# A change to a kernel

A Trainium2 kernel in Tile for eight cores. Each change is traced through the code before it is run; then its result is given, and at the end why.

## The inputs

From the reference program:

~~~python
kernel_name = 'mk_decoder_preln_d1_seqx_r8_e365d6'
~~~

The reference program's inputs, by name, type and shape, before any split over the cores:

~~~text
x: bfloat16 [8, 128, 512]
ctx_4096: bfloat16 [8, 128, 512]
L0_attn_Wq: bfloat16 [512, 512]
L0_attn_Wk: bfloat16 [128, 512]
L0_attn_Wv: bfloat16 [128, 512]
L0_attn_Wo: bfloat16 [512, 512]
L0_xattn_Wq: bfloat16 [512, 4096]
L0_xattn_Wk: bfloat16 [512, 512]
L0_xattn_Wv: bfloat16 [512, 512]
L0_xattn_Wo: bfloat16 [4096, 512]
L0_ffn_gate_w: bfloat16 [512, 8]
L0_ffn_up_w: bfloat16 [512, 1024]
L0_ffn_down_w: bfloat16 [1024, 512]
L0_ffn_fc1_w: bfloat16 [512, 256]
L0_ffn_fc2_w: bfloat16 [256, 512]
L0_ffn_expert_w: bfloat16 [256, 256]
L0_ffn_ln_gamma: bfloat16 [512]
L0_ffn_ln_beta: bfloat16 [512]
~~~

## The kernel

This version passes the check below.

~~~python
import math
import numpy as np
import concourse.bass as bass
from concourse import mybir
from concourse.libnrt import PhysicalAddress, TRN2_NUM_CORES_PER_NODE, get_dma_mask_from_physical, logical_to_physical_core_id
BF = mybir.dt.bfloat16
F32 = mybir.dt.float32
ACTF = mybir.ActivationFunctionType
ALU = mybir.AluOpType
X = mybir.AxisListType.X
EngT = mybir.EngineType
ORDER = (
    "kbd1 q1a S0 PF10 M01 Ve M00 B01 PF11 X01 q1add B00 M02 Tq1 X00 PF13 M03 B02 Eq1@A PF12 X02 S10 S11 "
    "M10 T02 B03 M12 E02@A B10 T01 X03 M13 B12 T00 E01@A M11 B13 X12 T03 E00@D V01 X10 B11 E03@D T12 X11 "
    "T10 E12@D V02 X13 V03 E10@D V00 T11 N0 T13 E11@A V10 V12 E13@D Tc0 V11 V13 Ec0@A W N1 W0 Tc1 Ec1@D "
    "W1 "
)
XORDER = (
    "Q0 K Qe0@D Q1 Ke@A S00 Qe1@A S01 M00 S11 M01 Q2 X00 M11 X01 N00 S10 R M10 X11 T00 Q3 E00@D N01 X10 "
    "Vl N11 Qe2@A N10 S21 Ve@A S20 DT1 M21 T01 Qe3@A M20 X21 S31 S30 E01@D M30 X20 PV0 M31 Q4 X30 N21 Q5 "
    "N20 Oe0@A N30 X31 DT2 Y00 Qe5@D PV1 Qe4@A N31 S51 Oe1@A S50 M51 S40 DT3 S41 M50 Y10 X51 Y11 M40 PV2 "
    "X50 M41 Q6 N51 X40 N50 Q7 Qe6@A Oe2@D DT5 X41 N40 S61 PV3 M61 Qe7@A Y20 Oe3@A N41 S60 S71 X61 M60 "
    "Y30 DT4 M71 Y31 X60 PV5 N61 S70 Oe5@A N60 Y21 X71 M70 Y50 DT6 PV4 N71 Y01 Oe4@A T71 X70 Y40 E71@D "
    "Y41 N70 PV6 T70 Oe6@A Y51 E70@D PV7 Y60 Oe7@A Y61 Y70 Y71 "
)
CORES = ("core_a", "core_b", "hbm")
def input_shard_spec():
    return {"x": (CORES, None, None), "ctx_4096": (CORES, None, None)}
def _rope_tables(t_len, dh):
    theta, factor, hi, lo, orig = 500000.0, 32.0, 4.0, 1.0, 1024
    inv = 1.0 / theta ** (np.arange(0, dh, 2, dtype=np.float32) / dh)
    wavelen = 2.0 * math.pi / inv
    cut_lo, cut_hi = orig / hi, orig / lo
    scaled = np.where(wavelen > cut_hi, inv / factor, inv)
    smooth = (orig / wavelen - lo) / (hi - lo)
    smoothed = (1.0 - smooth) * scaled / factor + smooth * scaled
    medium = ~(wavelen < cut_hi) & ~(wavelen > cut_lo)
    inv = np.where(medium, smoothed, scaled).astype(np.float32)
    freqs = np.arange(t_len, dtype=np.float32)[:, None] * inv[None, :]
    c, s = np.cos(freqs), np.sin(freqs)
    return np.concatenate([c, c, -s, s], axis=1).astype(np.float32)
def _routes(node_id_4):
    phys = [logical_to_physical_core_id(g, node_id_4, trn_type="TRN2") for g in range(TRN2_NUM_CORES_PER_NODE)]
    return {p: (g % 8, phys[g - g % 8], get_dma_mask_from_physical(p, phys[g - g % 8])) for g, p in enumerate(phys)}
def kernel(tc, ins, outs):
    nc = tc.nc
    out = outs[0]
    P = 128
    x_d, c_d = ins["x"], ins["ctx_4096"]
    par = np.zeros((P, 2), np.float32)
    for p in range(P):
        par[p, (p // 16) % 2] = 1.0
    consts_np = np.concatenate([_rope_tables(P, 16), par], axis=1).astype(np.float32)
    consts_d = nc.inline_tensor(consts_np, name="rope_par")
    with (
        tc.sbuf_pool(name="w", bufs=1) as wp,
        tc.sbuf_pool(name="a", bufs=1) as ap,
        tc.sbuf_pool(name="r", bufs=3) as rp,
        tc.psum_pool(name="ps", bufs=1) as pp,
        tc.manual_schedule(engines={EngT.PE, EngT.Activation, EngT.DVE, EngT.Pool, EngT.SP}),
    ):
        bank = [0, 0]
        def psum(tag, shape, dt=F32):
            if tag == "A":
                tag = f"A{bank[0] % 4}"
                bank[0] += 1
            elif tag == "T":
                tag = "TU"[bank[1] % 2]
                bank[1] += 1
            elif tag == "T1":
                tag = "T"
            return pp.tile(shape, dt, name="ps" + tag, tag=tag, bufs=1)
        x_sb = ap.tile([P, 512], BF, name="x_sb")
        nc.sync.dma_start(out=x_sb[:], in_=x_d[0])
        kvT = wp.tile([P, 4, 256], BF, name="kvT")
        qT1 = wp.tile([P, 4, 512], BF, name="qT1")
        oT1 = wp.tile([P, 4, 512], BF, name="oT1")
        cT = ap.tile([P, 4, P], BF, name="cT")
        cst = wp.tile([P, 34], F32, name="cst")
        nc.sync.dma_start_transpose(out=kvT[:, :, 0:P], in_=ins["L0_attn_Wk"][:, :])
        for j in range(2):
            nc.sync.dma_start_transpose(out=qT1[:, :, 256 * j:256 * j + 256],
                                        in_=ins["L0_attn_Wq"][256 * j:256 * j + 256, :])
        nc.sync.dma_start_transpose(out=kvT[:, :, P:256], in_=ins["L0_attn_Wv"][:, :])
        nc.sync.dma_start_transpose(out=oT1[:], in_=ins["L0_attn_Wo"][:, :])
        nc.sync.dma_start_transpose(out=cT[:], in_=c_d[0])
        nc.gpsimd.dma_start(out=cst[:], in_=consts_d[:, :])
        wk2 = wp.tile([P, 4, 512], BF, name="wk2")
        wv2 = wp.tile([P, 4, 512], BF, name="wv2")
        nc.sync.dma_start(out=wk2[:], in_=ins["L0_xattn_Wk"].rearrange("(c p) e -> p c e", p=P))
        nc.sync.dma_start(out=wv2[:], in_=ins["L0_xattn_Wv"].rearrange("(c p) e -> p c e", p=P))
        wq2, wo2 = [], []
        wq2_v = ins["L0_xattn_Wq"].rearrange("(c p) (g n) -> p c g n", p=P, g=4)
        wo2_v = ins["L0_xattn_Wo"].rearrange("(g h p) o -> p g h o", p=P, g=4)
        def load_q(g):
            t = wp.tile([P, 4, 1024], BF, name=f"wq2_{g}")
            nc.sync.dma_start(out=t[:], in_=wq2_v[:, :, g, :])
            wq2.append(t)
        def load_o(g):
            t = wp.tile([P, 8, 512], BF, name=f"wo2_{g}")
            nc.sync.dma_start(out=t[:], in_=wo2_v[:, g])
            wo2.append(t)
        for g in range(4):
            load_q(g)
            if g < 2:
                load_o(g)
        def half(t, view, n):
            return [lambda h=h: nc.sync.dma_start(out=t[:, n * h:n * h + n], in_=view[:, n * h:n * h + n]) for h in range(2)]
        def whole(t, view):
            return lambda: nc.sync.dma_start(out=t[:], in_=view)
        wo2 += [wp.tile([P, 8, 512], BF, name=f"wo2_{g}") for g in (2, 3)]
        up = wp.tile([P, 4, 1024], BF, name="up")
        fc1 = wp.tile([P, 4, 256], BF, name="fc1")
        gate = wp.tile([P, 4, 8], BF, name="gate")
        expw = wp.tile([P, 2, 256], BF, name="expw")
        fc2 = wp.tile([P, 2, 512], BF, name="fc2")
        gam = wp.tile([P, 512], BF, name="gam")
        bet = wp.tile([P, 512], BF, name="bet")
        down = wp.tile([P, 8, 512], BF, name="down")
        o3 = half(wo2[3], wo2_v[:, 3], 4)
        u2 = half(up, ins["L0_ffn_up_w"].rearrange("(c p) n -> p c n", p=P), 2)
        d2 = half(down, ins["L0_ffn_down_w"].rearrange("(c p) n -> p c n", p=P), 4)
        later = [half(wo2[2], wo2_v[:, 2], 4), [o3[0]], [o3[1]], [u2[0]], [u2[1]],
                 [whole(fc1, ins["L0_ffn_fc1_w"].rearrange("(c p) n -> p c n", p=P)),
                  whole(gate, ins["L0_ffn_gate_w"].rearrange("(c p) n -> p c n", p=P)),
                  whole(expw, ins["L0_ffn_expert_w"].rearrange("(c p) n -> p c n", p=P)),
                  whole(fc2, ins["L0_ffn_fc2_w"].rearrange("(c p) n -> p c n", p=P)),
                  whole(bet, ins["L0_ffn_ln_beta"][:].partition_broadcast(P)),
                  whole(gam, ins["L0_ffn_ln_gamma"][:].partition_broadcast(P)), *d2]]
        nc.scalar.preload_act_table_set("natural_log_exp_and_others")
        ident = wp.tile([P, P], BF, name="ident")
        nc.gpsimd.memset(ident[:], 0.0)
        nc.gpsimd.affine_select(out=ident[:], in_=ident[:], compare_op=ALU.not_equal, fill=1.0,
                                base=0, pattern=[[-1, P]], channel_multiplier=1)
        nident = wp.tile([P, P], BF, name="nident")
        nc.gpsimd.memset(nident[:], 0.0)
        nc.gpsimd.affine_select(out=nident[:], in_=nident[:], compare_op=ALU.not_equal, fill=-1.0,
                                base=0, pattern=[[-1, P]], channel_multiplier=1)
        mask = wp.tile([P, P], BF, name="mask")
        nc.gpsimd.memset(mask[:], 0.0)
        nc.gpsimd.affine_select(out=mask[:], in_=mask[:], compare_op=ALU.is_ge, fill=-1e30,
                                base=0, pattern=[[-1, P]], channel_multiplier=1)
        zero = wp.tile([P, 512], BF, name="zero")
        nc.vector.memset(zero[:], 0.0)
        eps = wp.tile([P, 1], F32, name="eps")
        nc.vector.memset(eps[:], 1e-5)
        vaug = ap.tile([P, 8, 17], BF, name="vaug")
        nc.gpsimd.memset(vaug[:], 1.0)
        mm = nc.tensor.matmul
        vcopy, scopy = nc.vector.tensor_copy, nc.scalar.copy
        def transposes(tag, src, n=4):
            pt = psum(tag, [P, n, P], BF)
            for c in range(n):
                nc.tensor.transpose(pt[:, c, :], src[:, c * P:(c + 1) * P], ident[:])
            return pt
        wps = [None]
        def warm(n, tag="Y"):
            if n:
                w = psum(tag, [P, 512])
                for _ in range(n):
                    mm(w[:], zero[:, 0:P], zero[:], start=True, stop=True)
        def stats(srcs):
            st = rp.tile([P, len(srcs), 6], F32, name="st", tag=f"st{len(srcs)}")
            mv = rp.tile([P, 2], F32, name="mv", tag="mv")
            for i, s in enumerate(srcs):
                nc.vector.bn_stats(out=st[:, i, :], in_=s)
            nc.vector.bn_aggr(out=mv[:], in_=st[:])
            return mv
        def rstd(mv, bias):
            rs = rp.tile([P, 1], F32, name="rs", tag="rs")
            nc.scalar.activation(out=rs[:], in_=mv[:, 1:2], func=ACTF.Ln, bias=bias, scale=1.0)
            nc.scalar.activation(out=rs[:], in_=rs[:], func=ACTF.Exp, scale=-0.5)
            return rs
        def shift(out, src, mv, rs=None):
            if rs is None:
                nc.vector.tensor_scalar(out=out, in0=src, scalar1=mv[:, 0:1], scalar2=None, op0=ALU.subtract)
            else:
                nc.vector.tensor_scalar(out=out, in0=src, scalar1=mv[:, 0:1], scalar2=rs[:],
                                        op0=ALU.subtract, op1=ALU.mult)
        warm(7)
        mv = stats([x_sb[:]])
        xn = ap.tile([P, 512], BF, name="x1_n")
        shift(xn[:], x_sb[:], mv)
        xnT = ap.tile([P, 4, P], BF, name="x1_T")
        pth = [transposes("T", xn[:, 256 * h:256 * h + 256], n=2) for h in range(2)]
        rs = rstd(mv, eps[:])
        tab = ap.tile([P, 32], F32, name="tab")
        nc.vector.tensor_scalar(out=tab[:], in0=cst[:, 0:32], scalar1=rs[:], scalar2=None, op0=ALU.mult)
        vcopy(out=xnT[:, 0:2], in_=pth[0][:])
        scopy(out=xnT[:, 2:4], in_=pth[1][:])
        sps = {}
        def prefill(r, p):
            s = sps[r, p] = psum((f"A{p}", ("O", "Y", "A0", "A1")[p])[r], [P, 4, P])
            mm(s[:], ident[:], mask[:].unsqueeze(1).to_broadcast([P, 4, P]), start=True, stop=True)
        prefill(0, 0)
        k_ps = psum("T", [P, P])
        for c in range(4):
            mm(k_ps[:], xnT[:, c, :], kvT[:, c, 0:P], start=c == 0, stop=c == 3)
        q_ps = []
        for j in range(2):
            q_ps.append(psum("YO"[j], [P, 256]))
            for c in range(4):
                mm(q_ps[j][:], xnT[:, c, :], qT1[:, c, 256 * j:256 * j + 256], start=c == 0, stop=c == 3)
            if j == 0:
                prefill(0, 1)
        prefill(0, 2)
        prefill(0, 3)
        def rope(src, nh, name, expand=False):
            a = ap.tile([P, nh, 16], BF, name=name + "_a")
            b = ap.tile([P, nh, 2, 8], BF, name=name + "_b")
            o = None if expand else ap.tile([P, nh, 16], BF, name=name + "_r")
            v3 = src.rearrange("p (h d) -> p h d", d=16)
            v4 = src.rearrange("p (h u d) -> p h u d", u=2, d=8)
            def do_b():
                nc.vector.tensor_tensor(
                    out=b[:], in0=v4[:, :, ::-1, :],
                    in1=tab[:, 16:32].rearrange("p (u d) -> p u d", u=2).unsqueeze(1).to_broadcast([P, nh, 2, 8]), op=ALU.mult)
            def do_a():
                nc.vector.tensor_tensor(out=a[:], in0=v3, in1=tab[:, 0:16].unsqueeze(1).to_broadcast([P, nh, 16]),
                                        op=ALU.mult)
            def add():
                nc.vector.tensor_tensor(out=o[:].rearrange("p h d -> p (h d)"), in0=a[:].rearrange("p h d -> p (h d)"),
                                        in1=b[:].rearrange("p h u d -> p (h u d)"), op=ALU.add)
            return ((a, b) if expand else o), do_b, do_a, add
        kadd, kb_, ka_, _ = rope(k_ps[:], 8, "k", expand=True)
        q0r, q0b, q0a, q0add = rope(q_ps[0][:], 16, "q0")
        kb_(), ka_(), q0b()
        kexp = ap.tile([P, 8, 4, 16], BF, name="kexp")
        nc.vector.tensor_tensor(out=kexp[:], in0=kadd[0][:].unsqueeze(2).to_broadcast([P, 8, 4, 16]),
                                in1=kadd[1][:].rearrange("p h u d -> p h (u d)").unsqueeze(2).to_broadcast([P, 8, 4, 16]), op=ALU.add)
        kexp = kexp[:].rearrange("p g r d -> p (g r d)")
        kpt = psum("T", [P, 4, P], BF)
        for c in range(4):
            nc.tensor.transpose(kpt[:, c, :], kexp[:, c * P:(c + 1) * P], ident[:])
        kbd = ap.tile([P, 2, 4, P], BF, name="kbd")
        def kbd_ev(h):
            for u in range(2):
                nc.scalar.activation(out=kbd[:, u, 2 * h:2 * h + 2], in_=kpt[:, 2 * h:2 * h + 2], func=ACTF.Copy,
                                     scale=cst[:, 32 + u:33 + u])
        kbd_ev(0)
        q1r, q1b, q1a, q1add = rope(q_ps[1][:], 16, "q1")
        q0a(), q0add()
        q1b()
        qT = ap.tile([P, 4, P], BF, name="qT")
        def q_T(h, copy):
            pt = transposes("T", [q0r, q1r][h][:].rearrange("p h d -> p (h d)"), n=2)
            copy(out=qT[:, 2 * h:2 * h + 2], in_=pt[:])
        q_T(0, vcopy)
        def scores(r, ps):
            for cc in range(2):
                c = 2 * r + cc
                for p in ps:
                    sl = slice(32 * p, 32 * p + 32)
                    mm(sps[r, p][:, 2 * cc:2 * cc + 2, :], qT[sl, c, :], kbd[sl, :, c, :],
                       start=False, stop=True, skip_group_check=True)
        kT2 = ap.tile([P, 4, 256], BF, name="kT2")
        v2 = ap.tile([P, 2, 512], BF, name="v2")
        def k_mm(hT):
            kp = psum("A", [P, 4, P])
            for g in range(4):
                for c in range(4):
                    mm(kp[:, g, :], wk2[:, c, g * P:(g + 1) * P], hT[:, c, :], start=c == 0, stop=c == 3)
            return kp
        def k_ev(j, kp, copy):
            copy(out=kT2[:, :, j * P:(j + 1) * P], in_=kp[:])
        def v_mm(hT):
            vp = psum("A", [P, 512])
            for c in range(4):
                mm(vp[:], hT[:, c, :], wv2[:, c, :], start=c == 0, stop=c == 3)
            return vp
        def v_ev(j, vp, copy):
            copy(out=v2[:, j, :], in_=vp[:])
        ctxn = ap.tile([P, 512], BF, name="ctxn")
        ctxT = ap.tile([P, 4, P], BF, name="ctxT")
        ctxps = [None, None]
        prs, prTs, mxs = {}, {}, {}
        v_ps = psum("Y", [P, P])
        for c in range(4):
            mm(v_ps[:], xnT[:, c, :], kvT[:, c, P:256], start=c == 0, stop=c == 3)
        tps = {}
        def ring_T(key, src, n):
            tps[key] = transposes("T", src, n)
        def op(name, eng=None):
            copy = scopy if eng == "A" else vcopy
            kind, arg = name[0], name[1:]
            r, p = (int(arg[0]), int(arg[1])) if len(arg) == 2 and arg.isdigit() else (None, None)
            if name == "q1a":
                q1a()
            elif name == "q1add":
                q1add()
            elif name == "kbd1":
                kbd_ev(1)
            elif name == "Ve":
                nc.scalar.activation(out=vaug[:, :, 0:16], in_=v_ps[:].rearrange("p (g d) -> p g d", g=8),
                                     func=ACTF.Copy, scale=rs[:])
            elif name == "Tq1":
                ring_T("q1", q1r[:].rearrange("p h d -> p (h d)"), 2)
            elif name == "Eq1":
                copy(out=qT[:, 2:4], in_=tps["q1"][:])
            elif name[:2] == "PF":
                prefill(1, int(name[3]))
            elif name == "S0":
                scores(0, range(4))
            elif kind == "S":
                scores(1, (2 * p, 2 * p + 1))
            elif name[:2] == "Tc":
                ring_T(name, ctxn[:, 256 * int(name[2]):256 * int(name[2]) + 256], 2)
            elif name[:2] == "Ec":
                h = int(name[2])
                copy(out=ctxT[:, 2 * h:2 * h + 2], in_=tps["Tc" + name[2]][:])
            elif kind == "M":
                mxs[r, p] = mx = rp.tile([P, 4], BF, name="mx", tag="mx", bufs=4)
                nc.vector.tensor_reduce(out=mx[:], in_=sps[r, p][:], axis=X, op=ALU.max)
            elif kind == "B":
                mm(sps[r, p][:], nident[:], mxs[r, p][:].unsqueeze(2).to_broadcast([P, 4, P]),
                   start=False, stop=True, skip_group_check=True)
            elif kind == "X":
                prs[r, p] = pr = rp.tile([P, 4, P], BF, name="pr", tag="pr", bufs=4)
                nc.scalar.activation(out=pr[:], in_=sps[r, p][:], func=ACTF.Exp, scale=0.25)
            elif kind == "T":
                ring_T((r, p), prs[r, p][:].rearrange("p h k -> p (h k)"), 4)
            elif kind == "E":
                prTs[r, p] = prT = rp.tile([P, 4, P], BF, name="prT", tag="prT", bufs=4)
                copy(out=prT[:], in_=tps[r, p][:])
            elif kind == "V":
                if ctxps[r] is None:
                    ctxps[r] = psum(f"A{2 + r}", [P, 16, 17])
                for j in range(4):
                    hl = 8 * (j // 2) + 2 * p + j % 2
                    mm(ctxps[r][:, hl, :], prTs[r, p][:, j, :], vaug[:, (16 * r + hl) // 4, :], start=True, stop=True)
            elif kind == "N":
                r = int(arg)
                rec = rp.tile([P, 16], F32, name="rec", tag="rec")
                nc.vector.reciprocal(out=rec[:], in_=ctxps[r][:, :, 16])
                nc.vector.tensor_tensor(out=ctxn[:, 256 * r:256 * r + 256].rearrange("p (h d) -> p h d", d=16),
                                        in0=ctxps[r][:, :, 0:16], in1=rec[:].unsqueeze(2).to_broadcast([P, 16, 16]),
                                        op=ALU.mult)
            elif name == "W":
                for h in range(2):
                    mm(x2_ps[h][:], ident[:], x_sb[:, 256 * h:256 * h + 256], start=True, stop=False)
            elif kind == "W":
                for h in range(2):
                    for c in range(2 * int(arg), 2 * int(arg) + 2):
                        mm(x2_ps[h][:], ctxT[:, c, :], oT1[:, c, 256 * h:256 * h + 256], start=False, stop=c == 3)
        x2_ps = None
        for name in ORDER.split():
            if name == "W":
                x2_ps = [psum(t, [P, 256]) for t in "OY"]
            op(*name.split("@"))
        bank[0] = 0
        kp, vp = k_mm(cT), v_mm(cT)
        mv = stats([x2_ps[0][:], x2_ps[1][:]])
        rs = rstd(mv, eps[:])
        nb = rp.tile([P, 1], F32, name="nb")
        xn = ap.tile([P, 512], BF, name="x2_n")
        x2T = ap.tile([P, 4, P], BF, name="x2_T")
        nc.vector.scalar_tensor_tensor(out=nb[:], in0=mv[:, 0:1], scalar=-1.0, in1=rs[:], op0=ALU.mult, op1=ALU.mult)
        shift(xn[:, 0:256], x2_ps[0][:], mv, rs)
        nc.scalar.activation(out=xn[:, 256:512], in_=x2_ps[1][:], func=ACTF.Identity, bias=nb[:], scale=rs[:])
        pt = transposes("T", xn[:, 0:256], n=2)
        vcopy(out=x2T[:, 0:2], in_=pt[:])
        pt = transposes("T", xn[:, 256:512], n=2)
        vcopy(out=x2T[:, 2:4], in_=pt[:])
        k_ev(0, kp, scopy)
        v_ev(0, vp, scopy)
        x2 = ap.tile([P, 512], F32, name="x2")
        for h in range(2):
            scopy(out=x2[:, 256 * h:256 * h + 256], in_=x2_ps[h][:])
        x2h = ap.tile([P, 512], BF, name="x2h")
        x2l = ap.tile([P, 512], BF, name="x2l")
        nc.gpsimd.tensor_copy(out=x2h[:], in_=x2[:])
        nc.gpsimd.tensor_tensor(out=x2l[:], in0=x2[:], in1=x2h[:], op=ALU.subtract)
        every = ap.tile([P, 2, 8, 256], BF, name="every")
        nc.gpsimd.memset(every[:], 0.0)
        scale = 1.0 / math.sqrt(128.0)
        qTb, Sp, Pr, Sm, Pn, PTs, oTs, opp = {}, {}, {}, {}, {}, {}, {}, {}
        NB = 8
        def xop(name, eng=None):
            copy = scopy if eng == "A" else vcopy
            kind = name.rstrip("0123456789")
            num = name[len(kind):]
            b = int(num[0]) if num else 0
            u = int(num[1]) if len(num) > 1 else 0
            if kind == "K":
                Sp["K"] = k_mm(x2T)
            elif kind == "Ke":
                k_ev(1, Sp["K"], copy)
            elif kind == "Vl":
                Sp["V"] = v_mm(x2T)
            elif kind == "Ve":
                v_ev(1, Sp["V"], copy)
            elif kind == "R":
                for h in range(2):
                    mm(y_ps[h][:], ident[:], x2h[:, 256 * h:256 * h + 256], start=True, stop=False)
                    mm(y_ps[h][:], ident[:], x2l[:, 256 * h:256 * h + 256], start=False, stop=False)
            elif kind == "Q":
                qp = Sp["Q", b] = psum("A", [P, 4, P])
                for j in range(4):
                    col = (b % 2) * 512 + j * P
                    for c in range(4):
                        mm(qp[:, j, :], wq2[b // 2][:, c, col:col + P], x2T[:, c, :], start=c == 0, stop=c == 3)
            elif kind == "Qe":
                qTb[b] = rp.tile([P, 4, P], BF, name="qTb", tag="qTb", bufs=NB)
                if eng == "A":
                    nc.scalar.activation(out=qTb[b][:], in_=Sp["Q", b][:], func=ACTF.Copy, scale=scale)
                else:
                    nc.vector.tensor_scalar(out=qTb[b][:], in0=Sp["Q", b][:], scalar1=scale, scalar2=None, op0=ALU.mult)
            elif kind == "S":
                sp = Sp[b, u] = psum("A", [P, 2, 256])
                for j in range(2):
                    mm(sp[:, j, :], qTb[b][:, 2 * u + j, :], kT2[:, b // 2, :], start=True, stop=True)
            elif kind == "M":
                nm = mxs[b, u] = rp.tile([P, 2], F32, name="nm", tag="nm", bufs=6)
                nc.vector.tensor_reduce(out=nm[:], in_=Sp[b, u][:], axis=X, op=ALU.max, negate=True)
            elif kind == "X":
                pr = Pr[b, u] = rp.tile([P, 2, 256], BF, name="pr2", tag="pr2", bufs=6)
                sm = Sm[b, u] = rp.tile([P, 2], F32, name="sm", tag="sm", bufs=6)
                for j in range(2):
                    nc.scalar.activation(out=pr[:, j, :], in_=Sp[b, u][:, j, :], func=ACTF.Exp, bias=mxs[b, u][:, j:j + 1],
                                         accum_out=sm[:, j:j + 1])
            elif kind == "N":
                rc = rp.tile([P, 2], F32, name="rc", tag="rc", bufs=6)
                nc.vector.reciprocal(out=rc[:], in_=Sm[b, u][:])
                if b not in Pn:
                    Pn[b] = rp.tile([P, 4, 256], BF, name="pn", tag="pn", bufs=4)
                pn = Pn[b, u] = Pn[b][:, 2 * u:2 * u + 2]
                for j in range(2):
                    nc.vector.tensor_scalar(out=pn[:, j, :], in0=Pr[b, u][:, j, :], scalar1=rc[:, j:j + 1], scalar2=None,
                                            op0=ALU.mult)
            elif kind == "DT":
                pt = rp.tile([P, 8, P], BF, name="PTd", tag="PTd", bufs=4)
                nc.sync.dma_start_transpose(out=pt[:], in_=Pn[b][:].rearrange("p h k -> p (h k)"))
                PTs[b] = pt[:].rearrange("p (h c) t -> p c h t", c=2)
                for load in later.pop(0):
                    load()
            elif kind == "T":
                pt = PTs["p", b, u] = psum("A" if (b, u) == (NB - 1, 1) else "T1", [P, 2, 2, P], BF)
                for j in range(2):
                    for kc in range(2):
                        nc.tensor.transpose(pt[:, kc, j, :], Pn[b, u][:, j, kc * P:(kc + 1) * P], ident[:])
            elif kind == "E":
                if b not in PTs:
                    PTs[b] = rp.tile([P, 2, 4, P], BF, name="PT", tag="PT", bufs=2)
                copy(out=PTs[b][:, :, 2 * u:2 * u + 2, :], in_=PTs["p", b, u][:])
            elif kind == "PV":
                opp[b] = psum("O", [P, 4, P])
                g = b // 2
                for kc in range(2):
                    mm(opp[b][:], v2[:, kc, g * P:(g + 1) * P], PTs[b][:, kc], start=kc == 0, stop=kc == 1)
            elif kind == "Oe":
                oTs[b] = rp.tile([P, 4, P], BF, name="oT", tag="oT", bufs=NB)
                copy(out=oTs[b][:], in_=opp[b][:])
            elif kind == "Y":
                left_y.remove(name)
                last = [] if left_y else [2 * u + 1]
                for h in range(2):
                    for j in (2 * u, 2 * u + 1):
                        mm(y_ps[h][:], oTs[b][:, j, :], wo2[b // 2][:, (b % 2) * 4 + j, 256 * h:256 * h + 256], start=False,
                           stop=j in last)
        y_ps = [psum(t, [P, 256]) for t in "YU"]
        left_y = [n for n in XORDER.split() if n[0] == "Y"]
        bank[0] = 0
        for name in XORDER.split():
            xop(*name.split("@"))
        assert not later
        warm(4, "A")
        mv = stats([y_ps[0][:], y_ps[1][:]])
        nm3 = rp.tile([P, 1], F32, name="nm3")
        nc.vector.tensor_scalar(out=nm3[:], in0=mv[:, 0:1], scalar1=-1.0, scalar2=None, op0=ALU.mult)
        xn = ap.tile([P, 512], BF, name="x3_n")
        hT = ap.tile([P, 4, P], BF, name="x3_T")
        shift(xn[:, 0:256], y_ps[0][:], mv)
        nc.scalar.activation(out=xn[:, 256:512], in_=y_ps[1][:], func=ACTF.Identity, bias=nm3[:], scale=1.0)
        pt = transposes("T1", xn[:, 0:256], n=2)
        vcopy(out=hT[:, 0:2], in_=pt[:])
        pt = transposes("O", xn[:, 256:512], n=2)
        vcopy(out=hT[:, 2:4], in_=pt[:])
        x3 = ap.tile([P, 512], F32, name="x3")
        for h in range(2):
            scopy(out=x3[:, 256 * h:256 * h + 256], in_=y_ps[h][:])
        xb = ap.tile([P, 512], F32, name="xb")
        nc.gpsimd.tensor_tensor(out=xb[:], in0=x3[:], in1=bet[:], op=ALU.add)
        ve = ap.tile([P, 1], F32, name="ve")
        eps4 = ap.tile([P, 1], F32, name="eps4")
        nc.gpsimd.tensor_scalar(out=ve[:], in0=mv[:, 1:2], scalar1=1e-5, scalar2=None, op0=ALU.add)
        nc.gpsimd.tensor_tensor(out=eps4[:], in0=ve[:], in1=ve[:], op=ALU.mult)
        nc.gpsimd.tensor_scalar(out=eps4[:], in0=eps4[:], scalar1=1e-5, scalar2=None, op0=ALU.mult)
        hsq = ap.tile([P, 8, P], BF, name="hsq")
        hr = ap.tile([P, 8, P], BF, name="hr")
        def U(i0, n):
            u_ps = psum("A", [P, n, P])
            for k in range(n):
                i = i0 + k
                for c in range(4):
                    mm(u_ps[:, k, :], up[:, c, i * P:(i + 1) * P], hT[:, c, :], start=c == 0, stop=c == 3)
            nc.scalar.activation(out=hr[:, i0:i0 + n], in_=u_ps[:], func=ACTF.Relu)
        def square(i0, n):
            nc.vector.tensor_tensor(out=hsq[:, i0:i0 + n], in0=hr[:, i0:i0 + n], in1=hr[:, i0:i0 + n], op=ALU.mult)
        U(0, 4)
        xl = psum("A", [P, 2, P])
        for m in range(2):
            for c in range(4):
                mm(xl[:, m, :], fc1[:, c, m * P:(m + 1) * P], hT[:, c, :], start=c == 0, stop=c == 3)
        xlT = ap.tile([P, 2, P], BF, name="xlT")
        vcopy(out=xlT[:], in_=xl[:])
        lg = psum("T1", [P, 8])
        for c in range(4):
            mm(lg[:], hT[:, c, :], gate[:, c, :], start=c == 0, stop=c == 3)
        square(0, 4)
        m8 = rp.tile([P, 8], F32, name="m8")
        nc.vector.max(out=m8[:], in_=lg[:])
        sc = rp.tile([P, 1], F32, name="sc")
        nc.vector.tensor_tensor(out=sc[:], in0=m8[:, 0:1], in1=m8[:, 1:2], op=ALU.add)
        U(4, 2)
        U(6, 2)
        square(4, 2)
        ep = psum("O", [P, 256])
        for m in range(2):
            mm(ep[:], xlT[:, m, :], expw[:, m, :], start=m == 0, stop=m == 1)
        es = ap.tile([P, 256], BF, name="es")
        nc.vector.tensor_scalar(out=es[:], in0=ep[:], scalar1=sc[:], scalar2=None, op0=ALU.mult)
        square(6, 2)
        f_ps = [psum("A", [P, 256]) for _ in range(2)]
        def down_mm(h, ks):
            for i in ks:
                mm(f_ps[h][:], hsq[:, i, :], down[:, i, 256 * h:256 * h + 256], start=i == 0, stop=False)
        def fc2_mm(h):
            for m in range(2):
                mm(f_ps[h][:], eT[:, m, :], fc2[:, m, 256 * h:256 * h + 256], start=False, stop=m == 1)
        eT = ap.tile([P, 2, P], BF, name="eT")
        down_mm(0, range(4))
        down_mm(1, range(4))
        pt = transposes("T1", es[:], n=2)
        vcopy(out=eT[:], in_=pt[:])
        down_mm(0, range(4, 8))
        fc2_mm(0)
        down_mm(1, range(4, 8))
        fc2_mm(1)
        mv = stats([f_ps[0][:], f_ps[1][:]])
        rs = rstd(mv, eps4[:])
        za = ap.tile([P, 512], F32, name="za")
        fin = [ap.tile([P, 256], BF, name=f"fin{h}") for h in range(2)]
        for h in range(2):
            hs = slice(256 * h, 256 * h + 256)
            nc.vector.scalar_tensor_tensor(out=za[:, hs], in0=f_ps[h][:], scalar=mv[:, 0:1], in1=gam[:, hs],
                                           op0=ALU.subtract, op1=ALU.mult)
            nc.vector.scalar_tensor_tensor(out=fin[h][:], in0=za[:, hs], scalar=rs[:], in1=xb[:, hs], op0=ALU.mult, op1=ALU.add)
        pieces = [(h, slice(64 * k, 64 * k + 64)) for h in range(2) for k in range(2)]
        routes = [_routes(k) for k in range(2)]
        n_arms = TRN2_NUM_CORES_PER_NODE * (1 if routes[0] == routes[1] else 4)
        width = min(bin(m).count("1") for t in routes for _, _, m in t.values())
        with tc.collective(replica_groups=[list(range(8))], shared_outs=[every[:]], sems=4) as cc:
            for arm in tc.SwitchCoreId([EngT.Pool], n=n_arms):
                rank, dst, mask = routes[arm.node_id_4 & 1][arm.pa.phys]
                mask = sum(1 << e for e in [e for e in range(16) if mask >> e & 1][:width])
                if rank:
                    pa = PhysicalAddress.from_phys(dst, node_id=arm.node_id_4)
                    for i, (h, sl) in enumerate(pieces):
                        cc.remote_dma(every[sl, h, rank, :], fin[h][sl], remote_sem=cc.sems[i], pid=pa.pnc,
                                      routing_id=pa.rid, dma_engine_mask=mask)
                else:
                    cc.wait_entry_barrier(synchronizes=[every[:]])
                    for i, (h, sl) in enumerate(pieces):
                        cc.wait_inc(cc.sems[i], 7 * width, acquire=[every[sl, h]])
        for h in range(2):
            (nc.sync if h == 0 else nc.scalar).dma_start(out=out[0, :, 256 * h:256 * h + 256], in_=fin[h][:])
        for h, sl in pieces:
            nc.sync.dma_start(out=out[1:8, sl, 256 * h:256 * h + 256].rearrange("b t d -> t b d"), in_=every[sl, h, 1:8, :])
~~~

## The check

Each version is built for the chip and then run in the instruction-level simulator with its race detector on. The run must end, and the outputs must be finite and agree with the reference within bounds. A version can fail by a data race, a semaphore race, a deadlock, NaN or inf, wrong values, a read of memory that it has not written, or a refusal by the build. The simulator fills memory that was never written with NaN and refuses most reads of bytes that still belong to an earlier tile. Tile gives a tile its slot at its first write; tiles of one tag take their slots in the order in which the code first writes them, while other ready work may be reordered; a deadlock over slots is found when the kernel is built.

## Change 1, to the kernel above

~~~diff
--- before.py
+++ after.py
@@ -425,7 +425,7 @@
                     Pn[b] = rp.tile([P, 4, 256], BF, name="pn", tag="pn", bufs=4)
                 pn = Pn[b, u] = Pn[b][:, 2 * u:2 * u + 2]
                 for j in range(2):
-                    nc.vector.tensor_scalar(out=pn[:, j, :], in0=Pr[b, u][:, j, :], scalar1=rc[:, j:j + 1], scalar2=None,
+                    (nc.gpsimd if (b,u) in ((4,0),(5,1)) else nc.vector).tensor_scalar(out=pn[:, j, :], in0=Pr[b, u][:, j, :], scalar1=rc[:, j:j + 1], scalar2=None,
                                             op0=ALU.mult)
             elif kind == "DT":
                 pt = rp.tile([P, 8, P], BF, name="PTd", tag="PTd", bufs=4)
~~~

### Trace

1. There is one hunk, in `kind == "N"` of `xop`. The normalising `tensor_scalar` goes to `nc.gpsimd` for (4,0) and (5,1) and stays on `nc.vector` otherwise. Each affected name runs j = 0 and 1, so four instructions move. They touch `Pr` (tag pr2, 6 slots), `rc` (tag rc, 6) and `pn` (tag pn, 4). No PSUM tile, shape, index or pool size changes.

2. Are the operands legal for the new engine? `out=pn[:, j, :]` is a [128, 256] BF slice in SBUF, `in0=Pr[b, u][:, j, :]` is BF in SBUF, and `scalar1=rc[:, j:j + 1]` is F32 [128, 1] in SBUF. The Trainium skill bars GPSIMD from PSUM, and `rp` is an SBUF pool. The kernel already issues `nc.gpsimd.tensor_scalar` on F32 with an immediate, and a Pool `tensor_tensor` that mixes F32 and BF. A [P, 1] pointer scalar on this engine is new here; the Trainium skill does not say either way for GPSIMD. It is a small open risk.

3. Who writes the bytes read? `rc` comes from the DVE `reciprocal` in the same call; `Pr[5,1]` comes from `X51`, `Pr[4,0]` from `X40`, both on ACT. XORDER has `X51 Y11 M40 PV2 X50 M41 Q6 N51 X40 N50 ... DT5 X41 N40`, so both producers precede the readers. The reads now cross from DVE and ACT to Pool. These are tracked tiles, outside any critical section, so Tile places the semaphores, including reciprocal to Pool, which formerly stayed on DVE.

4. Pn slots. First writes run N00, N11, N21, N30, N51, N40, N61, N71, giving Pn 0, 1, 2, 3, 5, 4, 6, 7. Pn[5] takes Pn[0]'s slot, whose last reader is `T01` on PE, well before `PV0`. Pn[4] takes Pn[1]'s slot, read by `DT1`. Both Pool instructions happen to be the first writes of their tiles. Does N50 on DVE then take the slot first? N51 precedes N50 in the code, and the halves `2u:2u+2` are disjoint: N51 writes columns 2 to 3 and N50 writes 0 to 1. Neither overwrites the other.

5. Can DT5 read half a tile? `DT5` reads all of `Pn[5][:]`, so it depends on Pool's two writes and DVE's two. `DT4` likewise needs N40 on Pool and N41 on DVE. The SP queue merely waits longer. The `later` list has six entries for DT1, 2, 3, 5, 4, 6, unchanged. `PV5` and `PV4` depend on those DMAs.

6. Slot reuse of rc and pr2. The sequence of N is 00, 01, 11, 10, 21, 20, 30, 31, 51, 50, 40, 41, 61, 60, 71, 70. N51 is index 8 of 6 slots; if a later tile such as N71's, index 14, takes its rc slot, the DVE reciprocal there must follow Pool. X51 is also index 8 of its tag, so if X71 on ACT, index 14, takes its pr2 slot, it must follow Pool. N40 has index 10 of 16 entries, so likely nothing reuses its slots in these tags. Each reuse is a WAR that tile tracking covers.

7. Does the new cross-engine order close a cycle? Pool's stream up to `xb` is constant setup, `x2h`, `x2l`, the `every` memset, N51, N40, then `xb`. The x2 work needs only earlier ACT copies. N51 needs X51, its reciprocal and `T01`; N40 needs X40, its reciprocal and `DT1`. All stand earlier in code order. On N51 and N40, DVE, ACT and SP wait only at later items: DT5, DT4 and any tile that takes their slots, such as N71's or X71's. Every edge points forward, so no cycle.

8. Neighbours on Pool. The skill warns that consecutive Pool instructions do not synchronise the Q7 cores, which matters when one reads partitions another core wrote. N51 and N40 read nothing Pool wrote, and j = 0 and 1 write disjoint columns. The port shared with DVE is a lock, costing time, not order.

9. Values: the product is still BF `Pr` times F32 `rc`, rounded to BF; GPSIMD's ordinary elementwise path computes in fp32.

10. The forecast is a pass. The riskiest new access is `DT5` reading Pool's half of Pn[5]; `in_=Pn[b][:]` covers both halves, so tracked dependencies order it. The residual doubt is the build's view of the pointer scalar on Pool.

Verdict before the run: it passes the check (chance of passing: 90 in 100).

### Result

The version passed the check.

## Why change 1 passed

A near version was refused by the build:

~~~text
AssertionError: tensor_scalar on nc.gpsimd: op0=divide and op1=bypass must each be one of bypass, add, subtract, mult, max, min, is_equal, is_gt, is_ge, is_le, is_lt, the Pool engine's TENSOR_SCALAR op set (neuron-cc: NCC_IXCG966 "Instruction engine check failed (Pool)"; a bit-vector op pair is a Vector-engine-only form there, NCC_IBIR766). not_equal and the bit-vector ops run on nc.vector.tensor_scalar; divide, pow, mod and abs_max on neither engine's tensor_scalar
~~~

From that version to this one:

~~~diff
--- before.py
+++ after.py
@@ -420,10 +420,12 @@
                                          accum_out=sm[:, j:j + 1])
             elif kind == "N":
+                rc = rp.tile([P, 2], F32, name="rc", tag="rc", bufs=6)
+                nc.vector.reciprocal(out=rc[:], in_=Sm[b, u][:])
                 if b not in Pn:
                     Pn[b] = rp.tile([P, 4, 256], BF, name="pn", tag="pn", bufs=4)
                 pn = Pn[b, u] = Pn[b][:, 2 * u:2 * u + 2]
                 for j in range(2):
-                    (nc.gpsimd if (b,u) in ((4,0),(5,1)) else nc.vector).tensor_scalar(out=pn[:, j, :], in0=Pr[b, u][:, j, :], scalar1=Sm[b, u][:, j:j + 1], scalar2=None,
-                                            op0=ALU.divide)
+                    (nc.gpsimd if (b,u) in ((4,0),(5,1)) else nc.vector).tensor_scalar(out=pn[:, j, :], in0=Pr[b, u][:, j, :], scalar1=rc[:, j:j + 1], scalar2=None,
+                                            op0=ALU.mult)
             elif kind == "DT":
                 pt = rp.tile([P, 8, P], BF, name="PTd", tag="PTd", bufs=4)
~~~

The easiest place to break is the operation that the moved instruction asks of its new engine. The four moved calls, j = 0 and 1 for (4,0) and (5,1), use `op0=ALU.mult` with `scalar1=rc[:, j:j + 1]`, and `mult` is in the Pool TENSOR_SCALAR set that the message lists.

What permits `mult` is the pair of lines `rc = rp.tile([P, 2], F32, name="rc", tag="rc", bufs=6)` and `nc.vector.reciprocal(out=rc[:], in_=Sm[b, u][:])`. The near version lacked them and divided by `Sm[b, u][:, j:j + 1]` with `op0=ALU.divide`; the build refused `op0=divide and op1=bypass` on `nc.gpsimd`. By the same message divide is in neither engine's `tensor_scalar`, so the engine choice alone was not that fault. The deciding rule comes from the message.

The remaining risks are orders. `rc` is now written on DVE and read on Pool, `Pr` comes from ACT, and `DT5` reads both halves of `Pn[5]`, one from Pool and one from DVE. All are pool tiles outside a critical section, so Tile adds the waits. All operands are in SBUF, which keeps the PSUM bar of the GPSIMD page of the Trainium skill out of play.

The trace in hindsight. The forecast was right. Steps 2 and 5 carry it: SBUF operands, and tracked dependencies into `DT5`. Step 2 left open the [P, 1] pointer scalar on GPSIMD; the build and the simulator accept it, and the chip was not run. Step 2 never tested `mult` against the operations Pool allows, which is the point the near version turned on; step 9 only names the product.

Recounted: N51 and X51 have index 8, N40 index 10, N71 and X71 index 14, with 16 entries and 6 slots; `later` has six entries for six DT names. In step 4, Pn[5] is the fifth tile of its tag and takes Pn[0]'s slot, Pn[4] the sixth and takes Pn[1]'s.

To carry over. When a `tensor_scalar` moves from `nc.vector` to `nc.gpsimd`, check its op0 and op1 against the Pool engine's op set as well as its operands' memory, then check that the producers and readers now on other engines go through tracked tiles.
